# A change to a kernel

A Trainium2 kernel in raw Bass. Each change is traced through the code before it is run; then its result is given, and at the end why.

## The inputs

From the reference program:

~~~python
kernel_name = 'mk_cond_seq_d4_seqx_r8_38a781'
~~~

The reference program's inputs, by name, type and shape:

~~~text
x: float32 [32, 128, 144]
cond_1152: float32 [32, 144]
L0_cond_w_adaln: float32 [144, 864]
L0_cond_b_adaln: float32 [864]
L0_cond_w_qkv: float32 [144, 432]
L0_cond_b_qkv: float32 [432]
L0_cond_w_proj: float32 [144, 144]
L0_cond_b_proj: float32 [144]
L0_cond_w_gate: float32 [144, 4]
L0_cond_w1: float32 [4, 144, 576]
L0_cond_b1: float32 [4, 576]
L0_cond_w2: float32 [4, 576, 144]
L0_cond_b2: float32 [4, 144]
L1_cond_W_qkv: float32 [144, 432]
L1_cond_b_qkv: float32 [432]
L1_cond_W_proj: float32 [144, 144]
L1_cond_b_proj: float32 [144]
L1_cond_W_fc1: float32 [144, 576]
L1_cond_b_fc1: float32 [576]
L1_cond_W_fc2: float32 [576, 144]
L1_cond_b_fc2: float32 [144]
L1_cond_W_ada: float32 [144, 864]
L1_cond_b_ada: float32 [864]
L2_cond_g1: float32 [1]
L2_cond_g2: float32 [1]
L2_cond_qkv_w: float32 [432, 144]
L2_cond_qkv_b: float32 [432]
L2_cond_qg: float32 [1]
L2_cond_kg: float32 [1]
L2_cond_proj_w: float32 [144, 144]
L2_cond_proj_b: float32 [144]
L2_cond_fc1_w: float32 [576, 144]
L2_cond_fc1_b: float32 [576]
L2_cond_fc2_w: float32 [144, 576]
L2_cond_fc2_b: float32 [144]
L2_cond_ada_w: float32 [864, 144]
L2_cond_ada_b: float32 [864]
L3_cond_qkv_w: float32 [144, 432]
L3_cond_qkv_b: float32 [432]
L3_cond_proj_w: float32 [144, 144]
L3_cond_proj_b: float32 [144]
L3_cond_fc1_w: float32 [144, 576]
L3_cond_fc1_b: float32 [576]
L3_cond_fc2_w: float32 [576, 144]
L3_cond_fc2_b: float32 [144]
L3_cond_ada_w: float32 [144, 864]
L3_cond_ada_b: float32 [864]
~~~

## The kernel

This version passes the check below. Parts that the changes do not touch are left out, as marked.

~~~python
import math
from contextlib import ExitStack
from functools import partial
import concourse.bass as bass
from concourse import mybir
F32 = mybir.dt.float32
F32R = mybir.dt.float32r
BF16 = mybir.dt.bfloat16
I32 = mybir.dt.int32
ALU = mybir.AluOpType
ACT = mybir.ActivationFunctionType
AX = mybir.AxisListType
B, T, C = 32, 128, 144
H, D = 16, 9
HID = 576
E = 4
L = 4
G = 4
NG = B // G
TG = G * T
CM = 128
CR_CH = C - CM
REM = 4 * CR_CH + 2
QK_ROWS = 96
# ... lines 25 to 30 stand in the diff
KT = HID // 128 + 1
TAIL = HID - 128 * (KT - 1)
PAD = 128 - TAIL
VS = D + 1
VW = H * VS + 32
CR = 64
LN_EPS = 1e-6
RMS_EPS2 = 1e-24
MAGIC = 0x5F3759DF
TILES = [(e, t) for e in range(E) for t in range(KT - 1 + e % 2)]
NT = len(TILES)
BEHIND = 3
FC1_OF = [NT, KT, KT, KT]
Y_OF = [2, 2, 2, 2]
UNITS = 8
AHEAD = 5
# ... lines 47 to 62 left out
def turned_mlp(l, g):
    m, nxt = 16 * l + 8, 16 * l + 16
    more = l < L - 1
    return {0: [], 1: [m + 2], 2: [m + 3], 3: [m + 4] + [nxt] * more, 4: [m + 5], 5: [m + 6] + [nxt + 1] * more,
            6: [m + 7], 7: [nxt + 2] * more}[g]
# ... lines 68 to 82 left out
def build(nc, io):
    ctx = ExitStack()
    with ctx:
        def sb(name, shape, dt=F32):
            return ctx.enter_context(nc.sbuf_tensor(name, shape, dt))
        def sem(name):
            return ctx.enter_context(nc.semaphore(name))
        X = sb("X", [T, B, C])
        ident = sb("ident", [128, 128])
        maskb = sb("maskb", [TB, 2, T], BF16)
        identb = sb("identb", [128, 128], BF16)
# ... lines 94 to 118 left out
        hT = sb("hT", [CM, 3, TG])
        hmod = sb("hmod", [REM - 2, TG])
        hhi = sb("hhi", [REM - 2, TG], F32R)
        hr = sb("hr", [REM, 3, TG], F32R)
        parts = sb("parts", [QK_ROWS, 3, 3, TG], BF16)
        res = sb("res", [QK_ROWS, 2, TG])
        qk = sb("qk", [128, 2, 3, 8, TG], BF16)
        qq, kk = qk[:, 0], qk[:, 1]
        negm = sb("negm", [T, G, 2, 64], BF16)
        mT = sb("mT", [128, G, T], BF16)
        prob = sb("prob", [T, 6, 512])
        V = sb("V", [T, 3, G, VW])
        OT = sb("OT", [128, 2, 4, T])
        rec = sb("rec", [T, 2, H])
        On = sb("On", [T, G, C])
        Onr = sb("Onr", [T, G, 4, CR_CH])
        OnT = sb("OnT", [CM, TG])
        ohi = hhi
        onr = sb("onr", [REM, TG], F32R)
        gx = sb("gx", [T, 2, 2, C])
        hid = sb("hid", [128, KT, TG])
# ... lines 140 to 148 left out
        ss = sb("ss", [T, G, 2 * H])
        glog = ss[:].rearrange("t b h -> t (b h)")
        rs = sb("rs", [T, G, 2 * H])
        def one_hot(rows, at, shape):
            return identb[rows, at:at + 1].to_broadcast(shape)
        prob_f = prob[:].rearrange("p a n -> p (a n)")
        hid_f = hid[:].rearrange("p k t -> p (k t)")
        def by_token(n):
            room = prob_f if n < 18 else hid_f
# ... lines 158 to 160 left out
        maskf = wfc2_f[0:TB, L * C:L * C + 2 * T].rearrange("p (a t) -> p a t", a=2)
        gsb = wfc2_f[0:2 * B, 0:L * C].rearrange("b (l n) -> b l n", l=L)
        vt = [wfc1[0:TOK_V[0], E - 1, 0:TG], wfc2[0:TOK_V[1], E - 1].rearrange("p k c -> p (k c)")[:, 0:TG]]
        def gates_by_row(g):
            room = qk[:, 0, 2] if g == 0 else qk[:, (g - 1) % 2, 1]
            return room.rearrange("p h t -> p (h t)").bitcast(F32).rearrange("p (e t) -> p e t", e=E)
        def turned_cw(g):
            return hid_f[0:E * G, KT * TG - T:] if g == 0 else prob_f[0:E * G, 2 * TG:2 * TG + T]
        b2rows = prob_f[:, 0:E * C].rearrange("t (e c) -> t e c", e=E)
        rt = wfc2[:, E - 1].rearrange("p k c -> p (k c)")[:, TG:TG + G * 2 * H].rearrange("t (b h) -> t b h", b=G)
        def turned_v(n):
            room = qk[0:G * D, n - 24, 2].rearrange("p h t -> p (h t)").bitcast(F32) if n < 26 else hid_f[0:G * D]
            return room[:, 0:H * T]
        qk_f = qk[:].rearrange("p a r h t -> p (a r h t)").bitcast(F32)
        at1, at2 = 4 * TG, 16 * TG
# ... lines 176 to 180 left out
        NST = 3
        wtmp = hid_f[0:REM, NST * HID:NST * HID + HID].bitcast(F32R)
        stage = hid_f[0:REM, 0:NST * HID].rearrange("p (s n) -> p s n", s=NST)
        pairs = [ctx.enter_context(nc.psum_tensor(f"banks{2 * i}", [128, 2, 512], F32)) for i in range(4)]
        bank = [pairs[i // 2][:, i % 2, :] for i in range(8)]
        qk_scr = nc.dram_tensor("qk_scr", [2, 2, 3, D, H, TG], BF16, kind="Internal").ap()
        tok_scr = nc.dram_tensor("tok_scr", [2, 2, 4, G, 3, D, H, 32], BF16, kind="Internal").ap()
        v_scr = nc.dram_tensor("v_scr", [2, 4, G, D, H, 32], F32, kind="Internal").ap()
        cw_scr = nc.dram_tensor("cw_scr", [2, E, G, T], F32, kind="Internal").ap()
        gate_scr = nc.dram_tensor("gate_scr", [L, 2, B, C], F32, kind="Internal").ap()
        q_si, q_id, q_c, q_w0 = sem("q_si"), sem("q_id"), sem("q_c"), sem("q_w0")
        q_wp = sem("q_wp")
        q_x, q_x4 = [sem(f"q_x{i}") for i in range(4)], sem("q_x4")
        q_ada = [sem(f"q_ada{l}") for l in range(L)]
        q_w1 = sem("q_w1")
# ... lines 196 to 201 stand in the diff
        q_vw, q_vr, q_mask = sem("q_vw"), sem("q_vr"), sem("q_mask")
        q_wg, q_b2, q_cww, q_gw = sem("q_wg"), sem("q_b2"), sem("q_cww"), sem("q_gw")
        q_g = [sem("q_g0"), sem("q_g1")]
        s_ada, s_ht, s_hr, s_qk, s_qt = sem("s_ada"), sem("s_ht"), sem("s_hr"), sem("s_qk"), sem("s_qt")
        s_v, s_sm, s_mt, s_st, s_pv = sem("s_v"), sem("s_sm"), sem("s_mt"), sem("s_st"), sem("s_pv")
        s_otok, s_ont, s_onr, s_pj = sem("s_otok"), sem("s_ont"), sem("s_onr"), sem("s_pj")
        s_fc1, s_y, s_lg, s_vt = sem("s_fc1"), sem("s_y"), sem("s_lg"), sem("s_vt")
        a_si, a_gt, a_ht, a_p1, a_qt = sem("a_si"), sem("a_gt"), sem("a_ht"), sem("a_p1"), sem("a_qt")
        a_sq, a_exp, a_v, a_ot, a_ont = sem("a_sq"), sem("a_exp"), sem("a_v"), sem("a_ot"), sem("a_ont")
        a_gelu, a_ha, a_oa, a_vt = sem("a_gelu"), sem("a_ha"), sem("a_oa"), sem("a_vt")
        d_set, d_wa, d_ws, d_mod, d_stat = sem("d_set"), sem("d_wa"), sem("d_ws"), sem("d_mod"), sem("d_stat")
        d_mv, d_hm, d_hr, d_rep = sem("d_mv"), sem("d_hm"), sem("d_hr"), sem("d_rep")
        d_r1, d_sm, d_mt, d_rec = sem("d_r1"), sem("d_sm"), sem("d_mt"), sem("d_rec")
        d_on, d_onr, d_gate, d_ss = sem("d_on"), sem("d_onr"), sem("d_gate"), sem("d_ss")
        d_nw, d_qn, d_top, d_cw, d_y = sem("d_nw"), sem("d_qn"), sem("d_top"), sem("d_cw"), sem("d_y")
        g_zero, g_set, g_ra, g_rb, g_rc = sem("g_zero"), sem("g_set"), sem("g_ra"), sem("g_rb"), sem("g_rc")
        g_rd, g_rs, g_xn, g_xr, g_p2, g_p3 = sem("g_rd"), sem("g_rs"), sem("g_xn"), sem("g_xr"), sem("g_p2"), sem("g_p3")
        g_x, g_ew, g_ox, d_xn = sem("g_x"), sem("g_ew"), sem("g_ox"), sem("d_xn")
        s_k, d_hg, d_bi, s_ct, d_ct = sem("s_k"), sem("d_hg"), sem("d_bi"), sem("s_ct"), sem("d_ct")
        s_mod, d_ms = sem("s_mod"), sem("d_ms")
        s_gl, d_gl = sem("s_gl"), sem("d_gl")
# ... lines 223 to 225 left out
            chunks += [("qkv", l), ("proj", l)]
        NEAR = 2
        EARLY = len(chunks)
        chunks += [("fc1", l - 1) for l in range(1, L)]
        WIDTH = {"qkv": 3 * C, "proj": C, "fc1": HID, "gate": E}
        SPLIT = {"qkv": rqkv, "proj": rproj, "fc1": rfc1}
        def slot(what, k):
            return k - (L - 1) if what == "fc1" and k >= L - 1 else k
        def staged(i):
            return i % NST if i < EARLY else i - EARLY
        def written(n):
            return 64 * (n + 1) if n < 24 else 64 * 24 + 192 * (n + 1 - 24)
        def fetched(n):
            return 96 * (n // 3 + 1)
        def normal(k):
# ... lines 241 to 249 stand in the diff
            at = (G * c + b) * TG
# ... lines 251 to 256 stand in the diff
                done = q_st[i % NST] if i < EARLY else q_late[i - EARLY]
                if NST <= i < EARLY:
                    sp.wait_ge(d_ws, CR + i - NST + 1)
                src, bias = io.rest(what, k)
                q.dma_start(stage[0:4 * CR_CH, staged(i), 0:n], src.unsqueeze(0).to_broadcast([4, CR_CH, n])) \
                    .then_inc(done, 16)
                if bias is not None:
                    q.dma_start(stage[4 * CR_CH:REM, staged(i), 0:n], bias.unsqueeze(0).to_broadcast([2, n])) \
                        .then_inc(done, 16)
            def load_ada(l):
                sp.dma_start(ada[:, l, :], io.ada_w[l][0:CM, :]).then_inc(q_ada[l], 16)
                sp.dma_start(adar[0:CR_CH, l, :], io.ada_w[l][CM:C, :]).then_inc(q_ada[l], 16)
                sp.dma_start(adar[CR_CH:CR_CH + 1, l, :], io.ada_b[l].unsqueeze(0)).then_inc(q_ada[l], 16)
            def save_gates(l):
                sp.wait_ge(a_gt, CR + l + 1)
                sp.dma_start(gate_scr[l].rearrange("w b c -> (w b) c"), gsb[:, l, :]).then_inc(q_gs[l], 16)
            xv = io.x.rearrange("b t c -> t b c")
            load_ada(0)
            sp.dma_start(X[:, 0:G, :], xv[:, 0:G, :]).then_inc(q_x[0], 16)
            load_chunk(0)
            sp.dma_start(wqkv[:, 0, :], io.qkv_w[0][0:CM, :]).then_inc(q_w0, 16)
            sp.dma_start(X[:, G:2 * G, :], xv[:, G:2 * G, :]).then_inc(q_x[1], 16)
            load_ada(1)
            sp.dma_start(X[:, 2 * G:3 * G, :], xv[:, 2 * G:3 * G, :]).then_inc(q_x[2], 16)
# ... lines 281 to 286 stand in the diff
                _, w2, b2 = io.mlp(k)
                at = slot("fc1", k)
                sp.dma_start(wfc2[:, at, 0:KT - 1, :], w2[0:128 * (KT - 1), :].rearrange("(k p) c -> p k c", p=128)) \
                    .then_inc(done, 16)
                if k >= L - 1:
                    r0 = TAIL * (at % 2)
                    sp.dma_start(wfc2[r0:r0 + TAIL, at - at % 2, KT - 1, :], w2[128 * (KT - 1):HID, :]).then_inc(done, 16)
                    return
                sp.dma_start(wfc2[0:TAIL, at, KT - 1, :], w2[128 * (KT - 1):HID, :]).then_inc(done, 16)
                sp.dma_start(wfc2[TAIL:TAIL + 1, at, KT - 1, :], b2.unsqueeze(0)).then_inc(done, 16)
            def far_weights(g):
                k = L - 1 + g // 2
                if g % 2 == 0:
                    load_first(k, q_w1)
                else:
                    load_second(k, q_w1)
                if g == 0:
                    sp.dma_start(wgate[:], io.gate_w[0:CM, :]).then_inc(q_wg, 16)
# ... lines 305 to 308 left out
            def spread_weights(g):
# ... lines 310 to 322 left out
                sp.dma_start(gates_by_row(g).rearrange("p e t -> p (e t)"),
                             cw_scr[g % 2].rearrange("e b t -> (e b t)").unsqueeze(0).to_broadcast([128, E * TG])) \
                    .then_inc(q_gw, 16)
            def load_gates(i1):
                l, w, g = i1 // 16, i1 % 16 // 8, i1 % 8
                sp.wait_ge(d_gate, CR + 2 * i1 - 2)
                sp.dma_start(gbuf[:, i1 % 2, :, :].rearrange("t b c -> t (b c)"),
                             gate_scr[l, w, G * g:G * g + G, :].rearrange("b c -> (b c)").unsqueeze(0)
                             .to_broadcast([T, G * C])).then_inc(q_g[i1 % 2], 16)
            def write_parts(l, n):
# ... lines 333 to 336 left out
                for m in range(3):
                    sp.wait_ge(a_p1, CR + 3 * n + m + 1)
                    sp.wait_ge(g_p2, CR + 3 * n + m + 1)
                    sp.wait_ge(g_p3, CR + 3 * n + m + 1)
                    for side in range(2):
                        a = max(0, QK_DIMS * m - D * side)
                        b = min(D, QK_DIMS * (m + 1) - D * side)
                        if a >= b:
                            continue
                        r0 = H * (a + D * side) - QK_ROWS * m
                        src = parts[r0:r0 + H * (b - a), m]
                        if l < 3:
                            sp.dma_start(qk_scr[p, side, :, a:b].rearrange("a d h t -> (d h) a t"), src).then_inc(q_w, 16)
                            continue
                        for part in range(3):
                            sp.dma_start(tok_scr[p, side, :, :, part, a:b].rearrange("c b d h w -> (d h) (c b) w"),
                                         src[:, part].rearrange("r (a w) -> r a w", w=32)).then_inc(q_w, 16)
            def read_parts(l, n):
                p, r = n % 2, n % 3
# ... lines 356 to 361 stand in the diff
                if n == 26:
# ... lines 363 to 368 stand in the diff
                        row = 64 * s
                        for first, many in runs:
                            if l < 3:
                                src = qk_scr[p, side, first:first + many, :, 8 * s:8 * s + 8].rearrange("a d h t -> (a d) (h t)")
                                dst = qk[row:row + many * D, side, r].rearrange("r h t -> r (h t)")
                            else:
                                src = tok_scr[p, side, 2 * s:2 * s + 2, :, first:first + many] \
                                    .rearrange("c b a d h w -> (a d) (c b) (h w)")
                                dst = qk[row:row + many * D, side, r]
                            sp.dma_start(dst, src).then_inc(q_r[r][s], 16)
                            row += many * D
            def turn_values(n):
                sp.wait_ge(s_v, CR + 2 * n)
                sp.wait_ge(q_vw, 32 * (n - 24 + 1))
                sp.dma_start(turned_v(n).rearrange("r (y x) -> r y x", y=4),
                             v_scr[n % 2].rearrange("y b d h w -> (b d) y (h w)")).then_inc(q_vr, 16)
            def masks_in():
                sp.wait_ge(s_st, CR + 8 * 24)
                sp.wait_ge(s_sm, CR + 8 * 24)
                for r in range(3):
                    for s in range(2):
                        for side in range(2):
                            row = 64 * s + KS
                            sp.dma_start(qk[row:row + TB, side, r].rearrange("r h t -> r (h t)")
                                         .rearrange("r (x t) -> r x t", t=T),
                                         maskb[:, side, :].unsqueeze(1).to_broadcast([TB, 8 * G, T])) \
# ... lines 395 to 434 left out
            def mlp(l):
# ... lines 436 to 438 left out
                if l == 0:
                    sp.wait_ge(s_pv, CR + UNITS * 8)
                    sp.dma_start(b2rows.rearrange("t e c -> t (e c)"),
                                 io.moe_b2.rearrange("e c -> (e c)").unsqueeze(0).to_broadcast([128, E * C])) \
                        .then_inc(q_b2, 16)
                for g in range(8):
                    if g < 7 or l < 3:
                        load_gates(m0 + g + 1)
                    if l == 0 and g in (1, 2, 3):
                        sp.dma_start(wqkv[:, g, :], io.qkv_w[g][0:CM, :]).then_inc(q_wq[g - 1], 16)
                        sp.dma_start(wproj[:, g, :], io.proj_w[g][0:CM, :]).then_inc(q_wq[g - 1], 16)
# ... lines 450 to 459 left out
                    if l == 3:
                        sp.wait_ge(g_x, CR + 2 * (m0 + g + 1))
                        sp.dma_start(io.out.rearrange("b t c -> t b c")[:, G * g:G * g + G, :], X[:, G * g:G * g + G, :]) \
# ... lines 463 to 468 left out
        def _(pe):
            for x in (s_ada, s_ht, s_hr, s_qk, s_qt, s_v, s_sm, s_mt, s_st, s_pv, s_otok, s_ont, s_onr, s_pj, s_fc1,
                      s_y, s_lg, s_vt, s_mod, s_k, s_ct, s_gl):
                pe.sem_inc(x, CR)
            def layer_mods(l):
# ... lines 474 to 477 left out
                for w in range(2):
                    out, cols = bank[7][B * w:B * w + B, 0:3 * C], slice(3 * C * w, 3 * C * w + 3 * C)
                    pe.matmul(out, si[:], ada[:, l, cols], start=True, stop=False)
                    mm = pe.matmul(out, sir[:], adar[:, l, cols], start=False, stop=True)
                mm.then_inc(s_ada, 1)
            def turn_mods(l):
# ... lines 484 to 488 left out
                for s in range(2):
                    mm = pe.transpose(bank[4][0:REM - 2, 2 * B * (s + 2):2 * B * (s + 3)],
                                      mods_r[:, s].rearrange("b k c -> b (k c)"), ident[0:2 * B, 0:2 * B])
                mm.then_inc(s_mod, 1)
            def t_main(k, o):
                i = NTH[k]
                pe.wait_ge(*normal(k))
                for b in range(G):
                    mm = pe.transpose(bank[o][:, T * b:T * b + T], xn[:, i % 2, b, 0:CM], ident[:])
                mm.then_inc(s_ht, 1)
            def t_rem(k, o):
                i = NTH[k]
                pe.wait_ge(g_xr, CR + i + 1)
                for b in range(G):
                    mm = pe.transpose(bank[o][0:REM - 2, T * b:T * b + T],
                                      xr[:, i % 2, b].rearrange("t r c -> t (r c)"), ident[:])
                mm.then_inc(s_hr, 1)
# ... lines 506 to 508 left out
            def q_and_k(l, n, m, o):
                out = bank[o][0:QK_ROWS, :]
                if l == 2:
                    pe.wait_ge(d_qn, CR + 8 * (n - 16) + (8 if m else 4))
                    qs, _ = by_token(n)
                    for b in range(G):
                        mm = pe.transpose(out[:, T * b:T * b + T], qs[:, b, QK_ROWS * m:QK_ROWS * m + QK_ROWS], ident[:])
                    mm.then_inc(s_qk, 1)
# ... lines 517 to 521 left out
                if l == 3:
                    h, r = (x.rearrange("c (b i y z) -> c y b i z", b=G, i=TB, y=4) for x in (h, r))
# ... lines 524 to 532 left out
            def values_by_dim(n, m, o):
                k = 48 + n % 8
                wait_normed(k)
                h, r = (x[:, slot_of(k), :].rearrange("c (b i y z) -> c y b i z", b=G, i=TB, y=4) for x in (hT, hr))
# ... lines 537 to 539 left out
            def values(l, n, q, o):
                if l == 3:
                    pe.wait_ge(q_vr, 16 * (n - 24 + 1))
                    for j in range(8 * q, 8 * q + 8):
                        at = TG * (j // 4) + j % 4
                        mm = pe.transpose(bank[o][:, G * D * (j % 8):G * D * (j % 8 + 1)],
                                          turned_v(n)[:, at:TG * (j // 4 + 1):4], ident[0:G * D, 0:G * D])
                    mm.then_inc(s_v, 1)
# ... lines 548 to 550 left out
                for b in (2 * q, 2 * q + 1):
                    out, at = bank[o][:, C * (b % 2):C * (b % 2) + C], slice(T * b, T * b + T)
                    pe.matmul(out, hT[:, slot_of(k), at], wqkv[:, l, 2 * C:3 * C], start=True, stop=False)
                    mm = pe.matmul(out, hr[:, slot_of(k), at], rqkv[:, l, 2 * C:3 * C], start=False, stop=True)
                mm.then_inc(s_v, 1)
            def scores_for_max(l, U):
                n = U // UNITS
                pe.wait_ge(d_sm, CR + U)
                if U % UNITS == 0:
                    for s in range(2):
                        pe.wait_ge(q_r[n % 3][s], fetched(n))
                for i in range(4):
                    for s in range(2):
                        mm = pe.matmul(bank[s][:, T * i:T * i + T], operand(l, 0, n, U, s, i),
                                       operand(l, 1, n, U, s, i), start=True, stop=True)
                mm.then_inc(s_sm, 1)
# ... lines 567 to 584 stand in the diff
                mm.then_inc(s_st, 1)
            def weigh(U):
                n, u = U // UNITS, U % UNITS
                pe.wait_ge(a_exp, CR + U + 1)
                if u % 2 == 0:
                    pe.wait_ge(a_ot, CR + U // 2)
                for s in range(2):
                    for i in range(4):
                        h = 8 * s + 4 * (u % 2) + i
                        mm = pe.matmul(bank[4][32 * i:32 * i + 32, T * (2 * s + u % 2):T * (2 * s + u % 2 + 1)],
                                       V[:, n % 3, u // 2, VS * h:VS * h + 32],
                                       prob[:, 2 * (U % 3) + s, T * i:T * i + T], start=True, stop=True)
                mm.then_inc(s_pv, 1)
            def to_tokens(nb):
                pe.wait_ge(a_ot, CR + nb + 1)
                for c in range(4):
                    mm = pe.transpose(bank[7][:, T * c:T * c + T], OT[:, nb % 2, c, :], ident[:])
                mm.then_inc(s_otok, 1)
            def on_main(n, o):
                pe.wait_ge(d_on, CR + 4 * (n + 1))
                for b in range(G):
                    mm = pe.transpose(bank[o][:, T * b:T * b + T], On[:, b, 0:CM], ident[:])
                mm.then_inc(s_ont, 1)
            def on_rem(n, o):
                pe.wait_ge(g_ox, CR + n + 1)
                for b in range(G):
                    mm = pe.transpose(bank[o][0:REM - 2, T * b:T * b + T], Onr[:, b].rearrange("t r c -> t (r c)"), ident[:])
                mm.then_inc(s_onr, 1)
            def project(l, n, q, o):
# ... lines 614 to 618 left out
                for b in (2 * q, 2 * q + 1):
                    out, at = bank[o][:, C * (b % 2):C * (b % 2) + C], slice(T * b, T * b + T)
                    pe.matmul(out, OnT[:, at], wproj[:, l, :], start=True, stop=False)
                    mm = pe.matmul(out, onr[:, at], rproj[:, l, :], start=False, stop=True)
                mm.then_inc(s_pj, 1)
            def gate_logits(g, o):
# ... lines 625 to 636 left out
                for b in range(G):
                    out, at = bank[o][32 * b:32 * b + E, 0:T], slice(T * b, T * b + T)
                    mm = pe.matmul(out, rgate[:].bitcast(F32), hr[:, h, at].bitcast(F32), start=False, stop=True)
                mm.then_inc(s_lg, 1)
# ... lines 641 to 654 left out
            def attention(l):
                n0, m0, last = 8 * l, 16 * l, 64 * l + 64
# ... lines 657 to 697 left out
                for g in range(8):
                    n, m = n0 + g, m0 + g
                    new = turned_at(l, g)
                    for u in range(UNITS):
                        U = UNITS * n + u
                        if u % 2 == 1 and U + 3 < last:
# ... lines 704 to 706 left out
                        if U + AHEAD < last:
                            scores_for_max(l, U + AHEAD)
                        if U + 1 < last:
                            scores(l, U + 1)
                        if u % 2 == 0 and (g or u):
                            nb = U // 2 - 1
                            pe.wait_ge(d_mt, CR + min(nb + 3, last // 2))
# ... lines 714 to 829 left out
            def mlp(l):
# ... lines 831 to 853 left out
                def expert_second(g, j):
# ... lines 855 to 864 left out
                    for b in range(G):
                        mm = pe.matmul(bank[4 + b // 2][:, C * (b % 2):C * (b % 2) + C], hid[:, i % KT, T * b:T * b + T],
                                       wfc2[:, e - (t == KT - 1), t, :], start=False,
                                       stop=(j == NT - 1 and b % 2 == 1))
                        if j == NT - 1 and b % 2:
                            mm.then_inc(s_y, 1)
                    if j < NT - 1:
                        mm.then_inc(s_k, 1)
                def second(g, f0, b):
# ... lines 874 to 880 left out
                    for t in range(KT):
                        if b == 0:
                            pe.wait_ge(a_gelu, CR + f0 + t + 1)
                        rows = 128 if t < KT - 1 else TAIL + 1
                        mm = pe.matmul(bank[4 + q][:, C * (b % 2):C * (b % 2) + C], hid[0:rows, t, T * b:T * b + T],
                                       wfc2[0:rows, k, t, :], start=(t == 0), stop=(t == KT - 1))
                    if b % 2:
                        mm.then_inc(s_y, 1)
# ... lines 889 to 912 left out
                def after_tile(g, t):
                    if g == 0 and t == 1:
                        pe.wait_ge(d_mt, CR + 4 * N)
# ... lines 916 to 1042 left out
        def _(act):
# ... lines 1044 to 1077 left out
            def values_out(l, n, q, o):
# ... lines 1079 to 1084 left out
                out = V[:, n % 3, 2 * q:2 * q + 2, 0:H * VS].rearrange("t b (h e) -> t b h e", e=VS)[:, :, :, 0:D]
                act.activation(out, bank[o][:, 0:2 * C].rearrange("t (b h d) -> t b h d", b=2, h=H), ACT.Copy) \
                    .then_inc(a_v, 1)
            def values_by_dim_out(n, m, o):
                i = 2 * (n - 24) + m
                act.wait_ge(s_vt, CR + i + 1)
                if n > 24:
                    act.wait_ge(q_vw, 32 * (n - 24))
                act.activation(vt[m], bank[o][0:TOK_V[m], :], ACT.Copy).then_inc(a_vt, 1)
                if n >= 26:
                    act.wait_ge(q_vr, 16 * (n - 2 - 24 + 1))
                act.wait_ge(a_vt, CR + i + 1)
                d0 = TOK_V[0] // H * m
                act.dma_start(v_scr[n % 2, :, :, d0:d0 + TOK_V[m] // H].rearrange("y b d h w -> (d h) (y b) w"),
                              vt[m].rearrange("r (a w) -> r a w", w=32)).then_inc(q_vw, 16)
            def weights(l, U):
                scale = 3.0 if l == 2 else float(D) ** -0.5
# ... lines 1102 to 1107 stand in the diff
                act.activation(OT[:, P % 2], bank[4][:].rearrange("p (c t) -> p c t", t=T), ACT.Copy).then_inc(a_ot, 1)
            def out_main(n, o):
                act.wait_ge(s_ont, CR + n + 1)
                act.activation(OnT[:], bank[o][:], ACT.Copy).then_inc(a_ont, 1)
            def out_rem(n, o):
                act.wait_ge(s_onr, CR + n + 1)
                act.wait_ge(d_onr, CR + n)
                act.wait_ge(d_hr, CR + len(rounds))
                outs.append(n)
                act.activation(ohi[:], bank[o][0:REM - 2, :], ACT.Copy).then_inc(a_oa, 1)
            def attention(l):
                n0, m0, last = 8 * l, 16 * l, 64 * l + 64
                if l == 0:
                    gates(0)
                    mod_main(0, 6)
                    round_rem(0)
                    for m in range(3):
                        part1(0, m, m)
                    gates(1)
                    mod_main(1, 6)
                    round_rem(1)
                    values_out(0, 0, 0, 3)
                    values_out(0, 0, 1, 4)
                    for m in range(3):
                        part1(1, m, m)
                    gates(2)
                    mod_main(2, 6)
                    round_rem(2)
                    gates(3)
                    values_out(0, 1, 0, 3)
                    values_out(0, 1, 1, 4)
# ... lines 1139 to 1144 stand in the diff
                    new = turned_at(l, g)
                    q0 = 2 if l == 2 else 0
                    for u in range(UNITS):
                        U = UNITS * n + u
                        if q0 < u <= q0 + 3 and g < 6:
# ... lines 1150 to 1155 stand in the diff
                            round_rem(new)
                        if u == 1 and g > 0:
                            out_main(n - 1, 5)
                        if u == 2 and g > 0:
                            out_rem(n - 1, 5)
                        if new is not None and l != 2 and u in (3, 4):
                            mod_main(new, 6, range(2 * u - 6, 2 * u - 4))
                        if new is not None and l == 2 and u == 0:
                            mod_main(new, 6)
                        if l == 3 and g < 7 and u == 5:
                            values_out(l, n + 1, 0, 6)
                            values_out(l, n + 1, 1, 5)
                        if l == 3 and g < 6 and u >= 6:
                            values_by_dim_out(n + 2, u - 6, 12 - u)
                        if l < 3 and g < 6 and u == (1 if l == 2 else 6):
                            values_out(l, n + 2, 0, 6)
# ... lines 1172 to 1176 left out
            def mlp(l):
# ... lines 1178 to 1237 left out
                for g in range(8):
# ... lines 1239 to 1242 left out
                    for t in range(KT):
                        i, rows = f0 + t, min(128, HID - 128 * t)
# ... lines 1245 to 1247 left out
                        act.activation(hid[0:rows, t, :], bank[2 + i % 2][0:rows, :], func).then_inc(a_gelu, 1)
# ... lines 1249 to 1260 left out
            act.dma_start(si[:], io.cT[0:CM]).then_inc(q_si, 16)
            act.dma_start(ident[:], io.ident).then_inc(q_id, 16)
            act.wait_ge(d_set, CR + 1)
            act.dma_start(sir[0:CR_CH], io.cT[CM:C]).then_inc(q_si, 16)
            act.dma_start(masks[:], io.masks).then_inc(q_id, 16)
# ... lines 1266 to 1268 left out
            src, bias = io.rest(*chunks[1])
            act.dma_start(stage[0:4 * CR_CH, 1, 0:C], src.unsqueeze(0).to_broadcast([4, CR_CH, C])).then_inc(q_st[1], 16)
            act.dma_start(stage[4 * CR_CH:REM, 1, 0:C], bias.unsqueeze(0).to_broadcast([2, C])).then_inc(q_st[1], 16)
            act.dma_start(wproj[:, 0, :], io.proj_w[0][0:CM, :]).then_inc(q_wp, 16)
            act.dma_start(maskf, io.block_mask).then_inc(q_c, 16)
            for i, a in enumerate(io.gains):
                act.dma_start(gains[:, i:i + 1], a.unsqueeze(0).to_broadcast([128, 1])).then_inc(q_c, 16)
# ... lines 1276 to 1279 left out
        def _(dve):
            for x in (d_set, d_wa, d_ws, d_mod, d_stat, d_mv, d_hm, d_hr, d_r1, d_sm, d_mt, d_rec, d_on, d_onr, d_gate,
                      d_ss, d_nw, d_qn, d_top, d_cw, d_y, d_rep, d_xn, d_ms, d_hg, d_bi, d_ct, d_gl):
                dve.sem_inc(x, CR)
            def split_chunk(i):
                what, k = chunks[i]
                n = WIDTH[what]
                rows = REM - 2 if what == "gate" else REM
# ... lines 1288 to 1292 left out
                st = stage[0:rows, staged(i), 0:n]
                out = rgate[0:rows] if what == "gate" else SPLIT[what][:, slot(what, k), :]
                dve.wait_ge(d_ws, CR + (i if i < EARLY else i + 1))
                dve.tensor_copy(wtmp[0:rows, 0:n], st).then_inc(d_wa, 1)
                dve.wait_ge(d_wa, CR + i + 1)
                dve.scalar_tensor_tensor(out, wtmp[0:rows, 0:n].bitcast(F32), masks[0:rows, 1:2], st,
# ... lines 1299 to 1372 left out
                    dve.wait_ge(d_nw, done + 3 * i + 1)
                    dve.scalar_tensor_tensor(t, t, -0.5, s, ALU.mult, ALU.mult).then_inc(d_nw, 1)
                    dve.wait_ge(d_nw, done + 3 * i + 2)
                    dve.scalar_tensor_tensor(y, t, 1.5, y, ALU.add, ALU.mult).then_inc(d_nw, 1)
            def head_norms(n, side):
                r = n - 16
                qs, _ = by_token(n)
                dve.wait_ge(d_nw, CR + 12 * (r + 1))
                dve.wait_ge(a_qt, CR + 4 * (r + 1))
                for b in range(G):
                    v = qs[:, b, C * side:C * side + C].rearrange("t (d h) -> t d h", d=D)
                    dve.scalar_tensor_tensor(v, v, gains[:, 2 + side:3 + side],
                                             rs[:, b, H * side:H * side + H].unsqueeze(1).to_broadcast([T, D, H]),
                                             ALU.mult, ALU.mult).then_inc(d_qn, 1)
            def head_max(l, U):
                u = U % UNITS
# ... lines 1389 to 1401 stand in the diff
                o = bank[7][:].rearrange("q (h e) -> q h e", e=32)
                if b == 0:
                    dve.wait_ge(s_ont, CR + n)
                    dve.wait_ge(g_ox, CR + n)
                dve.reciprocal(rec[:, b % 2, :], o[:, :, D]).then_inc(d_rec, 1)
                dve.wait_ge(d_rec, CR + nb + 1)
                dve.tensor_tensor(On[:, b, :].rearrange("q (h d) -> q h d", d=D), o[:, :, 0:D],
                                  rec[:, b % 2, :].unsqueeze(2).to_broadcast([T, H, D]), ALU.mult).then_inc(d_on, 1)
            def split_out(n, o):
                dve.wait_ge(s_onr, CR + n + 1)
                dve.wait_ge(a_oa, CR + n + 1)
                dve.scalar_tensor_tensor(onr[0:REM - 2, :], ohi[:].bitcast(F32), masks[0:REM - 2, 0:1],
                                         bank[o][0:REM - 2, :], ALU.mult, ALU.add).then_inc(d_onr, 1)
            def gated(i1, q, src):
                dve.wait_ge(q_g[i1 % 2], 16 * (i1 // 2 + 1))
# ... lines 1417 to 1421 left out
            def attention(l):
                n0, m0, last = 8 * l, 16 * l, 64 * l + 64
# ... lines 1424 to 1464 left out
                for g in range(8):
# ... lines 1466 to 1469 left out
                    for u in range(UNITS):
                        U = UNITS * n + u
                        if u % 2 == 1 and U + 3 < last:
# ... lines 1473 to 1475 left out
                        if U + AHEAD < last:
# ... lines 1477 to 1517 left out
            def top2(g, part, o):
# ... lines 1519 to 1541 left out
                elif part == 2:
                    rank_by(3)
                    dve.tensor_tensor(lg[:], lg[:], lmax[:].unsqueeze(2).to_broadcast([T, G, E]), ALU.subtract) \
                        .then_inc(d_top, 1)
                    link(dve.tensor_scalar(rank[:], rank[:], 2.0, None, ALU.is_lt))
                else:
# ... lines 1548 to 1551 left out
                    link(dve.tensor_tensor(cw[:], cw[:], csum[:].unsqueeze(2).to_broadcast([T, G, E]), ALU.mult))
# ... lines 1553 to 1559 left out
            def mlp(l):
# ... lines 1561 to 1644 left out
                for g in range(8):
# ... lines 1646 to 1663 left out
                    if l == 1 and g in (4, 6):
                        head_sums(N + (g - 4) // 2)
                        head_factors(N + (g - 4) // 2)
                        for side in range(2):
                            head_norms(N + (g - 4) // 2, side)
# ... lines 1669 to 1686 left out
            def mods_out(l):
# ... lines 1688 to 1692 left out
                dve.tensor_copy(mods_r, src[:, :, CM:C].unsqueeze(2).to_broadcast([2 * B, 2, 4, CR_CH])).then_inc(d_ms, 1)
# ... lines 1694 to 1701 left out
            def set_up():
                dve.tensor_copy(identb[:], ident[:])
                dve.memset(negm[:], 0.0)
# ... lines 1705 to 1722 left out
        def _(pool):
            for x in (g_zero, g_set, g_ra, g_rb, g_rc, g_rd, g_rs, g_xn, g_xr, g_p2, g_p3, g_x, g_ew, g_ox):
                pool.sem_inc(x, CR)
            def prepare(k):
                factor(k)
                rows(k)
# ... lines 1729 to 1752 left out
            def rows(k):
# ... lines 1754 to 1765 left out
            def copies(k):
# ... lines 1767 to 1770 left out
                pool.tensor_copy(xr[:, p], xn[:, p, :, CM:C].unsqueeze(2).to_broadcast([T, G, 4, CR_CH])).then_inc(g_xr, 1)
# ... lines 1772 to 1778 left out
            def copy_rest(n):
                pool.wait_ge(d_on, CR + 4 * (n + 1))
                pool.wait_ge(s_onr, CR + n)
                pool.tensor_copy(Onr[:], On[:, :, CM:C].unsqueeze(2).to_broadcast([T, G, 4, CR_CH])).then_inc(g_ox, 1)
# ... lines 1783 to 1826 left out
            def mlp(l):
# ... lines 1828 to 1838 left out
                        add_to_x(m0 - 1)
                    for m in range(3):
                        if l == 0 and g < 7 and m == 1:
                            powers(g + 1)
                        if l in (0, 2) and g in (4, 6):
                            parts23(N + (g - 4) // 2, m)
                    if l == 1 and g in (5, 7):
                        parts23(N + (g - 5) // 2, 0)
                    for k in prepared_mlp(l, g):
                        copies(k)
                        pool.wait_ge(g_xr, CR + NTH[k] + 1)
                    add_to_x(m0 + g)
                if l == 1:
                    pool.wait_ge(g_x, CR + 2 * (m0 + 8))
                    parts23(N + 1, 1)
# ... lines 1854 to 1859 stand in the diff
            pool.wait_ge(g_set, CR + 1)
            pool.wait_ge(d_set, CR + 1)
            for l in range(L):
                attention(l)
                mlp(l)
class Inputs:
    pass
def kernel(**inputs):
    import numpy as np
    import concourse.bacc as bacc
    from concourse.bass_utils import run_bass_kernel_spmd
    nc = bacc.Bacc("TRN2", target_bir_lowering=False, num_devices=1)
    arrays = {}
    def put(name, a):
        a = np.ascontiguousarray(a)
        arrays["in_" + name] = a
        return nc.dram_tensor("in_" + name, list(a.shape), F32, kind="ExternalInput").ap()
    def given(name, turned=False):
        a = np.asarray(inputs[name])
        return put(name, a.T if turned else a)
    io = Inputs()
    io.x = given("x")
    io.cT = given("cond_1152", turned=True)
    io.ident = put("ident", np.eye(128, dtype=np.float32))
    masks = np.zeros((128, 2), np.float32)
    masks[CR_CH:2 * CR_CH, 0] = masks[3 * CR_CH:4 * CR_CH, 0] = -1.0
    masks[2 * CR_CH:4 * CR_CH, 1] = masks[REM - 1, 1] = -1.0
    io.masks = put("masks", masks)
    own = np.arange(T)[None, :] // 4 % TB == np.arange(TB)[:, None]
    io.block_mask = put("block_mask", np.stack([np.where(own, 0.0, MASK), own], axis=1).astype(np.float32))
    io.gains = [given("L2_cond_" + x) for x in ("g1", "g2", "qg", "kg")]
    ada = [("L0_cond_w_adaln", "L0_cond_b_adaln"), ("L1_cond_W_ada", "L1_cond_b_ada"),
           ("L2_cond_ada_w", "L2_cond_ada_b"), ("L3_cond_ada_w", "L3_cond_ada_b")]
    qkv = [("L0_cond_w_qkv", "L0_cond_b_qkv"), ("L1_cond_W_qkv", "L1_cond_b_qkv"),
           ("L2_cond_qkv_w", "L2_cond_qkv_b"), ("L3_cond_qkv_w", "L3_cond_qkv_b")]
    proj = [("L0_cond_w_proj", "L0_cond_b_proj"), ("L1_cond_W_proj", "L1_cond_b_proj"),
            ("L2_cond_proj_w", "L2_cond_proj_b"), ("L3_cond_proj_w", "L3_cond_proj_b")]
    fc1 = [("L1_cond_W_fc1", "L1_cond_b_fc1"), ("L2_cond_fc1_w", "L2_cond_fc1_b"), ("L3_cond_fc1_w", "L3_cond_fc1_b")]
    fc2 = [("L1_cond_W_fc2", "L1_cond_b_fc2"), ("L2_cond_fc2_w", "L2_cond_fc2_b"), ("L3_cond_fc2_w", "L3_cond_fc2_b")]
    def by_dim(a, n):
        a = np.asarray(a).reshape(-1, 3, H, D)
        turned = [a[:, i].swapaxes(1, 2) if i < n else a[:, i] for i in range(3)]
        return np.stack([t.reshape(-1, C) for t in turned], axis=1).reshape(-1, 3 * C)
    def pairs(names, turned):
        return [(given(w, turned=(i == turned)), given(b)) for i, (w, b) in enumerate(names)]
    def qkv_pairs(names):
        out = []
        for l, (w, b) in enumerate(names):
            weights = np.asarray(inputs[w])
            n = 3 if l == 3 else 2
            out.append((put(w, by_dim(weights.T if l == 2 else weights, n)), put(b, by_dim(inputs[b], n)[0])))
# ... lines 1911 to 1913 left out
    tails_meet = np.stack([np.roll(np.arange(HID), TAIL * (e % 2)) for e in range(E)])
    w1 = put("L0_cond_w1", np.take_along_axis(np.asarray(inputs["L0_cond_w1"]), tails_meet[:, None, :], 2))
    b1 = put("L0_cond_b1", np.take_along_axis(np.asarray(inputs["L0_cond_b1"]), tails_meet, 1))
    w2, b2 = (given("L0_cond_" + x) for x in ("w2", "b2"))
    io.moe_b2 = b2
# ... lines 1919 to 1921 left out
    io.ada_w, io.ada_b = [w for w, _ in ada], [b for _, b in ada]
    io.qkv_w, io.proj_w = [w for w, _ in qkv], [w for w, _ in proj]
    io.gate_w = given("L0_cond_w_gate")
    def rest(what, k):
        if what == "gate":
            return io.gate_w[CM:C, :], None
        w, b = {"qkv": qkv, "proj": proj, "fc1": fc1}[what][k]
        return w[CM:C, :], b
    io.rest = rest
    io.mlp = lambda k: (fc1[k][0], fc2[k][0], fc2[k][1])
    io.out = nc.dram_tensor("out", [B, T, C], F32, kind="ExternalOutput").ap()
    build(nc, io)
    result = run_bass_kernel_spmd(nc, [arrays], core_ids=[0])
    return result.results[0]["out"]
~~~

## The check

Each version is built for the chip and then run in the instruction-level simulator with its race detector on. The run must end, and the outputs must be finite and agree with the reference within bounds. A version can fail by a data race, a semaphore race, a deadlock, NaN or inf, wrong values, a read of memory that it has not written, or a refusal by the build. The simulator fills memory that was never written with NaN and refuses most reads of bytes that still belong to an earlier tile.

## Change 1, to the kernel above

~~~diff
--- before.py
+++ after.py
@@ -25,6 +25,7 @@
 QK_DIMS = QK_ROWS // H
 RUNS = (((0, 2), (0, 3), (0, 1)), ((0, 3), (0, 1), (0, 2)))
 KS = 6 * D
+RM = KS
 TB = T // H
 TOK_V = [96, 48]
 MASK = -1e30
@@ -196,6 +197,7 @@
         q_st = [sem(f"q_st{i}") for i in range(NST)]
         q_late, q_w2 = [sem(f"q_late{i}") for i in range(L - 1)], [sem(f"q_w2{i}") for i in range(L - 1)]
         q_wq = [sem(f"q_wq{i}") for i in range(L - 1)]
+        q_one, q_m = [sem(f"q_one{r}") for r in range(3)], [sem("q_m0"), sem("q_m1")]
         q_gs, q_out = [sem(f"q_gs{l}") for l in range(L)], sem("q_out")
         q_w = sem("q_w")
         q_r = [[sem(f"q_r{r}{s}") for s in range(2)] for r in range(3)]
@@ -241,9 +243,12 @@
             return (d_xn, CR + 4 * (NTH_DVE[k] + 1)) if k in NTH_DVE else (g_xn, CR + 4 * (NTH_POOL[k] + 1))
         fc1_base = [8 * sum(FC1_OF[:l]) for l in range(L + 1)]
         y_base = [8 * sum(Y_OF[:l]) for l in range(L + 1)]
-        def operand(l, side, n, U, s, i):
+        def maxima(l, b):
+            rows = negm[:, b].rearrange("t s j -> t (s j)")
+            return rows[:, 0:H].rearrange("t (s j) -> t s j", s=2) if l < 3 else negm[:, b]
+        def operand(l, side, n, U, s, i, more=0):
             b, c = U % UNITS // 2, U % 2
-            rows = KS if l < 3 else KS + TB
+            rows = KS + more if l < 3 else KS + TB
             tile = qk[64 * s:64 * s + rows, side, n % 3]
             if l < 3:
                 return tile[:, 4 * c + i, T * b:T * b + T]
@@ -251,6 +256,10 @@
             return tile.rearrange("r h t -> r (h t)")[:, at + i:at + TG:4]
         @block.sync
         def _(sp):
+            def row_of_ones(r):
+                sp.wait_ge(g_set, CR + 1)
+                sp.dma_start(qk[RM:RM + 65:64, 1, r].rearrange("s h t -> s (h t)"), prob_f[0:2, 0:4 * TG].bitcast(BF16)) \
+                    .then_inc(q_one[r], 16)
             def load_chunk(i, q=sp):
                 what, k = chunks[i]
                 n = WIDTH[what]
@@ -281,6 +290,8 @@
             load_ada(2)
             load_ada(3)
             sp.dma_start(X[:, 3 * G:4 * G, :], xv[:, 3 * G:4 * G, :]).then_inc(q_x[3], 16)
+            row_of_ones(0)
+            row_of_ones(1)
             def load_first(k, done):
                 sp.dma_start(wfc1[:, slot("fc1", k), :], io.mlp(k)[0][0:CM, :]).then_inc(done, 16)
             def load_second(k, done):
@@ -356,6 +367,8 @@
                 if 1 <= n < 3:
                     sp.wait_ge(d_mod, CR + L)
                     sp.wait_ge(s_mod, CR + L)
+                    if n == 1:
+                        row_of_ones(2)
                 if n >= 3:
                     sp.wait_ge(s_st, CR + 8 * (n - 2))
                     sp.wait_ge(s_sm, CR + 8 * (n - 2))
@@ -363,6 +376,8 @@
                     sp.wait_ge(s_v, CR + 2 * 26)
                 if n in (8, 10):
                     sp.wait_ge(d_hg, CR + NT * (1 if n == 8 else 8))
+                if n == 10:
+                    sp.dma_start(qk[RM:RM + 65:64, 1, 1], qk[RM:RM + 65:64, 1, 0]).then_inc(q_one[1], 16)
                 sp.wait_ge(q_w, written(n))
                 for s in range(2):
                     for side, runs in enumerate(RUNS):
@@ -567,18 +582,25 @@
             def turn_max(P):
                 pe.wait_ge(d_sm, CR + 2 * (P + 1))
                 pe.wait_ge(d_mt, CR + P)
-                pe.transpose(bank[7][:].bitcast(BF16)[:, 0:T], negm[:, P % G].rearrange("t s j -> t (s j)"), identb[:]) \
-                    .then_inc(s_mt, 1)
+                rows = negm[:, P % G].rearrange("t s j -> t (s j)")
+                n = 128 if P >= 96 else H
+                pe.transpose(bank[7][:].bitcast(BF16)[0:n, 0:T], rows[:, 0:n], identb[:]).then_inc(s_mt, 1)
             def scores(l, U):
                 n, u = U // UNITS, U % UNITS
                 pe.wait_ge(a_exp, CR + U)
-                pe.wait_ge(d_mt, CR + U // 2 + 1)
+                if l < 3:
+                    if u == 0 and n in (0, 1, 2, 10):
+                        pe.wait_ge(q_one[n % 3], 32 if n == 10 else 16)
+                    if u % 2 == 0:
+                        pe.wait_ge(q_m[U // 2 % 2], 16 * (U // 4 + 1))
+                else:
+                    pe.wait_ge(d_mt, CR + U // 2 + 1)
                 for i in range(4):
                     at = slice(T * i, T * i + T)
                     for s in range(2):
-                        pe.matmul(bank[2 + s][:, at], operand(l, 1, n, U, s, i), operand(l, 0, n, U, s, i),
-                                  start=True, stop=False)
-                    for s in range(2):
+                        mm = pe.matmul(bank[2 + s][:, at], operand(l, 1, n, U, s, i, 1), operand(l, 0, n, U, s, i, 1),
+                                       start=True, stop=l < 3)
+                    for s in range(2 if l == 3 else 0):
                         half = slice(64 * s, 64 * s + 64)
                         mm = pe.matmul(bank[2 + s][:, at], one_hot(half, 64 * s + 4 * (u % 2) + i, [64, T]), mT[half, u // 2, :],
                                        start=False, stop=True)
@@ -1102,6 +1124,10 @@
                 act.wait_ge(s_st, CR + U + 1)
                 act.wait_ge(s_pv, CR + U - 2)
                 act.activation(prob[:, 2 * (U % 3):2 * (U % 3) + 2, :], pairs[1][:], ACT.Exp, scale=scale).then_inc(a_exp, 1)
+            def row_of_maxima(P):
+                act.wait_ge(d_mt, CR + P + 1)
+                act.dma_start(qk[RM:RM + 65:64, 0, P // G % 3, :, T * (P % G):T * (P % G) + T],
+                              mT[0:H, P % G, :].rearrange("(s j) t -> s j t", s=2)).then_inc(q_m[P % 2], 16)
             def weighed_out(P):
                 act.wait_ge(s_pv, CR + 2 * P + 2)
                 act.wait_ge(s_otok, CR + P - 1)
@@ -1139,6 +1165,9 @@
                     act.wait_ge(d_mod, CR + L)
                 if l == 1:
                     act.wait_ge(d_bi, CR + E * 8)
+                if l < 3:
+                    row_of_maxima(32 * l)
+                    row_of_maxima(32 * l + 1)
                 weights(l, 64 * l)
                 for g in range(8):
                     n, m = n0 + g, m0 + g
@@ -1150,6 +1179,8 @@
                             part1(n + 2, u - q0 - 1, 6)
                         if U + 1 < last:
                             weights(l, U + 1)
+                        if l < 3 and u % 2 == 1 and U + 3 < last:
+                            row_of_maxima((U + 3) // 2)
                         if u % 2 == 1:
                             weighed_out(U // 2)
                         if u == 1 and new is not None:
@@ -1389,13 +1420,14 @@
                 dve.wait_ge(s_sm, CR + U + 1)
                 if u % 2 == 0:
                     dve.wait_ge(s_mt, CR + U // 2 - 3)
-                dve.tensor_reduce(negm[:, u // 2, :, 4 * (u % 2):4 * (u % 2) + 4],
+                dve.tensor_reduce(maxima(l, u // 2)[:, :, 4 * (u % 2):4 * (u % 2) + 4],
                                   pairs[0][:].rearrange("q s (h k) -> q s h k", k=T),
                                   AX.X, ALU.max, negate=True).then_inc(d_sm, 1)
             def max_out(P):
                 dve.wait_ge(s_mt, CR + P + 1)
                 dve.wait_ge(s_st, CR + 2 * (P - G + 1))
-                dve.tensor_copy(mT[:, P % G, :], bank[7][:].bitcast(BF16)[:, 0:T]).then_inc(d_mt, 1)
+                n = 128 if P >= 96 else H
+                dve.tensor_copy(mT[0:n, P % G, :], bank[7][:].bitcast(BF16)[0:n, 0:T]).then_inc(d_mt, 1)
             def normed(nb):
                 n, b = nb // G, nb % G
                 dve.wait_ge(s_otok, CR + nb + 1)
@@ -1854,6 +1886,7 @@
                     parts23(N + 1, 2)
             pool.memset(V[:], 0.0).then_inc(g_zero, 1)
             pool.memset(ebase[:], math.e)
+            pool.memset(prob_f[0:2, 0:4 * TG].bitcast(BF16), 1.0)
             pool.wait_ge(g_zero, CR + 1)
             ones = V[:].rearrange("t p b v -> t (p b) v")[:, :, 0:H * VS].rearrange("t a (h e) -> t a h e", e=VS)
             pool.memset(ones[:, :, :, D], 1.0).then_inc(g_set, 1)
~~~

### Trace

1. The hunks in order.
- `RM = KS` = 54.
- Semaphores `q_one[0..2]` and `q_m[0..1]` are added.
- `maxima` packs 16 bf16 columns for l < 3. `operand` gains `more`, giving 55 rows.
- `row_of_ones(r)` on SP copies `prob_f[0:2, 0:2048]`, as bf16, to qk rows 54 and 118, side 1. It is called for r = 0 and 1 at start and for r = 2 at n = 1; at n = 10 the r = 1 row is copied from r = 0.
- `turn_max` transposes 16 columns for P < 96.
- `scores` drops the one-hot matmuls and the `d_mt` wait for l < 3, and waits on `q_one` and `q_m`.
- ACT gains `row_of_maxima(P)`, from mT[0:16] to qk side 0.
- DVE `head_max` and `max_out` use the narrow forms.
- Pool adds a memset of 1.0 over `prob_f[0:2, 0:4 * TG]`.

2. Is the 55-row product right? Rows 0..53 hold dimensions, side 1 row 54 holds 1.0, and side 0 row 54 holds the negated maximum for (h, t). `stop=l < 3` closes each group at one matmul. For l = 3, `stop=False` stays and the one-hot matmul closes the group. The last `mm` exists in both branches and increments `s_st`. The arithmetic holds.

3. Narrow maxima: for b = 0, columns 0..15 split as s = 0, 1 by j = 0..7. Units 0 and 1 write j 0..3 and 4..7. The transpose gives rows 8s + j, which `(s j)` recovers. `set_up` zeroes all of negm and l = 3 uses the full 128 columns; stale columns 8..15 of half 0 reach mT rows 8..15, but the l = 3 one-hot picks only rows 64s + 0..7. No stale value is selected.

4. `q_m` counts: P = 0 and U = 0 need 16 on `q_m[0]`; P = 1 and U = 2 need 16 on `q_m[1]`; P = 2 and U = 4 need 32; P = 95 and U = 190 need 16 * 48 = 768 on `q_m[1]`, its 48th increment. Can P and P + 2 be in flight together? At U = 1, ACT issues P = 2 after `weights(2)`, which waits `s_st` for unit 2. That unit's scores followed unit 0's wait for `q_m[0]` ≥ 16. At U = 61 it issues P = 32 only if 64 < 64, so it does not; layer 1 then issues rows 32 and 33. The counts are ordered and no slot is shared.

5. The reuse of mT: `max_out(P)` waits `s_st` ≥ CR + 2(P - 3), so the scores of P - 4 are done, and they waited for that maxima DMA. Closed. The new `d_mt` wait on ACT does not close a cycle: row P at U = 2P - 3 needs maxima through unit 2P + 1, and AHEAD = 5 supplies them by U = 2P - 4.

6. Do other users of row 54 destroy the ones? `gates_by_row(g)` takes all 128 partitions of `qk[:, (g - 1) % 2, 1]`, so side 1, r = 1 is overwritten at g = 2, 4, 6. The copy at n = 10 follows the wait `d_hg` ≥ CR + NT * 8, and PE waits `q_one[1]` ≥ 32. g = 0 takes side 0, r = 2. `turned_v` takes rows 0..35. `masks_in` waits for `s_st` at 8 * 24. These close.

7. Set-up data in qk: at1 = 2048 and at2 = 8192 fp32 are qk[:, 0, 1] and qk[:, 1, 1]. The lines defining their users are left out. ACT waits `d_mod` before the first unit, which covers maxima writes. Whether the r = 1 ones row meets set-up rows cannot be decided from the printed lines.

8. The operand of `row_of_maxima`: `mT[0:H, ...].rearrange("(s j) t -> s j t", s=2)` is a source with a leading step of 8 partitions and a second dimension stepping one partition. The Trainium skill, DMA: Bandwidth & Descriptors, says an SBUF-side DMA pattern whose non-leading dimension steps whole partitions builds and runs but mis-addresses, since the partition comes from dim 0 only. With that reading, j = 1..7 would be taken from later bytes of partitions 0 and 8. This is a second hazard; whether the simulator models it is not shown.

9. Who owns the source of the ones? Pool writes 1.0 into prob rows 0 and 1, fp32 columns 0..2047, which are prob slots 0..3. The memset precedes the one that increments `g_set` on the same queue. The Trainium skill's GPSIMD page has each core take its share in turn and an instruction complete when all cores are done, so `g_set` covers it. The DMA's read of initialised bytes is ordered.

10. Who overwrites that source next? `weights(0, 0)` writes `prob[:, 0:2, :]`, all partitions, and `weights(0, 1)` writes slots 2 and 3. Exp of unit 0 waits `s_st` ≥ CR + 1 and `s_pv`. `scores(0, 0)` waits `a_exp`, `q_one[0]` ≥ 16 and `q_m[0]` ≥ 16. Only the r = 0 copy is thereby complete.

11. Is the r = 2 copy ordered before that exp? It is issued in `read_parts` for n = 1, after `d_mod` and `s_mod`. Its completion is waited for only by PE at n = 2, U = 16. Units from n = 1 enter `scores_for_max` at U + 5 = 8, so U = 3; exp of units 0 and 1 precedes that. Even the wait on `q_r[1]` comes only there, after those exps. ACT's `d_mod` wait is shared by SP, so it orders neither against the other.

12. The r = 1 copy is issued at start, with `q_one[1]` first waited for at n = 1, U = 8. Could issue order help? The DMA page says completion is not FIFO per issuing engine. Left-out old lines cannot wait on `q_one`, a new name. So nothing in the printed code orders the DMA reads of prob against ACT's writes to slots 0..3.

13. Ranking: the unordered prob read against the first exps holds for r = 2 even if one queue were taken as FIFO, because it may be issued after exp of unit 0. The partition-stepping source of step 8 is a second danger, depending on how the simulator addresses it. The forecast is a data race on prob between `row_of_ones` and `weights`.

Verdict before the run: it fails with a data race (chance of passing: 17 in 100).

### Result

The version was refused by the build.

~~~text
AssertionError: Cannot rearrange SBTensorHandle or PSumTensorHandle across different partitions
  line 1064, in build: @block.scalar
  line 1308, in _: attention(l)
  line 1169, in attention: row_of_maxima(32 * l)
  line 1130, in row_of_maxima: mT[0:H, P % G, :].rearrange("(s j) t -> s j t", s=2)).then_inc(q_m[P % 2], 16)
~~~

## Trying a fix

Step 8 found it: line 1130, called for P = 32 * l, rearranges `mT[0:H, ...]` across partitions, and the build refuses. The transfer needs a DRAM pass. Steps 11 and 12 took the `prob` reads for r = 2 and 1 as unordered; those rows get a source that `weights` never overwrites.

~~~diff
--- before.py
+++ after.py
@@ -188,4 +188,5 @@
         tok_scr = nc.dram_tensor("tok_scr", [2, 2, 4, G, 3, D, H, 32], BF16, kind="Internal").ap()
         v_scr = nc.dram_tensor("v_scr", [2, 4, G, D, H, 32], F32, kind="Internal").ap()
+        m_scr = nc.dram_tensor("m_scr", [2, H, T], BF16, kind="Internal").ap()
         cw_scr = nc.dram_tensor("cw_scr", [2, E, G, T], F32, kind="Internal").ap()
         gate_scr = nc.dram_tensor("gate_scr", [L, 2, B, C], F32, kind="Internal").ap()
@@ -199,4 +200,5 @@
         q_wq = [sem(f"q_wq{i}") for i in range(L - 1)]
         q_one, q_m = [sem(f"q_one{r}") for r in range(3)], [sem("q_m0"), sem("q_m1")]
+        q_mw = sem("q_mw")
         q_gs, q_out = [sem(f"q_gs{l}") for l in range(L)], sem("q_out")
         q_w = sem("q_w")
@@ -292,5 +294,4 @@
             sp.dma_start(X[:, 3 * G:4 * G, :], xv[:, 3 * G:4 * G, :]).then_inc(q_x[3], 16)
             row_of_ones(0)
-            row_of_ones(1)
             def load_first(k, done):
                 sp.dma_start(wfc1[:, slot("fc1", k), :], io.mlp(k)[0][0:CM, :]).then_inc(done, 16)
@@ -369,5 +370,7 @@
                     sp.wait_ge(s_mod, CR + L)
                     if n == 1:
-                        row_of_ones(2)
+                        sp.wait_ge(q_one[0], 16)
+                        for r1 in (1, 2):
+                            sp.dma_start(qk[RM:RM + 65:64, 1, r1], qk[RM:RM + 65:64, 1, 0]).then_inc(q_one[r1], 16)
                 if n >= 3:
                     sp.wait_ge(s_st, CR + 8 * (n - 2))
@@ -1127,6 +1130,8 @@
             def row_of_maxima(P):
                 act.wait_ge(d_mt, CR + P + 1)
+                act.dma_start(m_scr[P % 2], mT[0:H, P % G, :]).then_inc(q_mw, 16)
+                act.wait_ge(q_mw, 16 * (P + 1))
                 act.dma_start(qk[RM:RM + 65:64, 0, P // G % 3, :, T * (P % G):T * (P % G) + T],
-                              mT[0:H, P % G, :].rearrange("(s j) t -> s j t", s=2)).then_inc(q_m[P % 2], 16)
+                              m_scr[P % 2].rearrange("(s j) t -> s j t", s=2)).then_inc(q_m[P % 2], 16)
             def weighed_out(P):
                 act.wait_ge(s_pv, CR + 2 * P + 2)
~~~

The split into s and j now falls on DRAM. `q_mw` reaches 16 * (P + 1) before the second transfer, and PE's wait for P - 2 precedes reuse of `m_scr[P % 2]`. The later ones rows read `qk` slot 0, so only the r = 0 copy reads `prob`, and `scores(0, 0)` waits for it. New risks are one more semaphore and the left-out order of the set-up data in `qk`, which could still hide a race; passing is somewhat more likely than not. Chance of passing: 62 in 100.

The patched version passed the check.

The run confirms that the builder and the checker accept the patched version, which was not run on a chip. The patch cures the build fault and keeps the maxima in the product. It gives up the direct transfer: ACT now waits on `q_mw` before its later work, and the r = 1 ones row is no longer copied at start. No run showed the `prob` race, so the `row_of_ones` hunks are not proven alone. Two sentences of the try say too much. Step 8 found the expression but did not foresee the refusal. A DRAM pass is one way to move the maxima and not the only one: separate DMAs, each over a plain slice of partitions, would also leave dimension 0 unsplit.

## Why change 1 failed

The rule that decides the case is the message's: dimension 0 of an SBUF or PSUM handle is the partition, and the builder's `rearrange` does not split it. Before the change no line asked for this: `mT` went straight into the one-hot matmul as `mT[half, u // 2, :]`, which slices partitions and leaves them one dimension. The sync and tensor blocks stand before the scalar one and raised nothing.

On a chip. The build refuses this version, so no program exists and nothing reaches a chip.

The trace in hindsight. Step 8 went wrong. It quoted the right expression and the right property, then took "builds and runs but mis-addresses" from the Trainium skill's DMA page and asked only how the simulator would address it. A refusal was never weighed, and step 13 ranked the data race on prob first and this source second. A build refusal comes before any race can be seen. The printed neighbours showed the contrast: `src[:, part].rearrange("r (a w) -> r a w", w=32)` and the `vt[m]` view keep partition dimension `r` whole.

For r = 2 no printed wait orders the read of prob before the first exps, though a left-out line could. For r = 1 step 12 concludes too much. Within one ring a later packet's write comes after an earlier packet's read, so the later transfers that `scores_for_max` awaits through `q_r[0]` order that read where they share its rings. So a race for r = 1 is not established. The patched version lacks both reads: its rows for r = 1 and 2 come from `qk` slot 0, and `scores(0, 0)` waits for the one copy that still reads `prob`. The counts in step 4 (48 increments, 768) recount correctly, and they still hold, since each P still adds 16 to `q_m`.

To carry over. When a change adds a rearranged view of an SBUF or PSUM tensor, for a DMA or any other use, check first whether the pattern splits dimension 0; this builder refuses `"(s j) t -> s j t"` on an SBUF handle, so that comes before any question of addressing or ordering.
